# A change to a kernel

A Trainium2 kernel in Tile for eight cores. Each change is traced through the code before it is run; then its result is given, and at the end why.

## The inputs

From the reference program:

~~~python
kernel_name = 'mk_sandwich_d1_jaxref_r4_a225a8'
_drawn_inputs = setup_float32
def setup_float32(seed: int=0):
    np.random.seed(seed)
    _w = jnp.asarray
    def _L0_attn_setup():
        import jax, jax.numpy as jnp
        import numpy as np
        import math
        B, N, D, H = (8, 1024, 256, 16)
        DH = D // H
        key = jax.random.key(0)
        k1, k2, k3, k4 = jax.random.split(key, 4)
        s = 1.0 / math.sqrt(D)
        return {'x': jax.random.normal(k1, (B, N, D), dtype=jnp.float32), 'Wqk': jax.random.normal(k2, (D, D), dtype=jnp.float32) * s, 'Wv': jax.random.normal(k3, (D, D), dtype=jnp.float32) * s, 'Wo': jax.random.normal(k4, (D, D), dtype=jnp.float32) * s, 'tau': jnp.ones((H, 1, 1), dtype=jnp.float32)}
    _L0_attn_in = _L0_attn_setup()
    def _L0_ffn_setup():
        import jax, jax.numpy as jnp
        import numpy as np
        import math
        D_MODEL = 256
        D_FF = 1024
        NUM_EXPERTS = 8
        NUM_SHARED = 1
        E_ROUTED = NUM_EXPERTS - NUM_SHARED
        TOP_K = 2
        CAP_FACTOR = 1.25
        B, S = (4, 512)
        T = B * S
        CAPACITY = math.ceil(CAP_FACTOR * T * TOP_K / E_ROUTED)
        SHARED_SCALE = 1.0
        def _layernorm(x, g, b, eps=1e-05):
            mu = jnp.mean(x, axis=-1, keepdims=True)
            var = jnp.mean((x - mu) ** 2, axis=-1, keepdims=True)
            return (x - mu) * jax.lax.rsqrt(var + eps) * g + b
        key = jax.random.key(0)
        ks = jax.random.split(key, 10)
        s = 0.02
        return {'x': jax.random.normal(ks[0], (B, S, D_MODEL), dtype=jnp.float32), 'ln_g': jnp.ones((D_MODEL,), jnp.float32), 'ln_b': jnp.zeros((D_MODEL,), jnp.float32), 'Wr': jax.random.normal(ks[1], (D_MODEL, E_ROUTED), jnp.float32) * s, 'W1': jax.random.normal(ks[2], (E_ROUTED, D_MODEL, D_FF), jnp.float32) * s, 'W3': jax.random.normal(ks[3], (E_ROUTED, D_MODEL, D_FF), jnp.float32) * s, 'W2': jax.random.normal(ks[4], (E_ROUTED, D_FF, D_MODEL), jnp.float32) * s, 'W1s': jax.random.normal(ks[5], (D_MODEL, D_FF), jnp.float32) * s, 'W3s': jax.random.normal(ks[6], (D_MODEL, D_FF), jnp.float32) * s, 'W2s': jax.random.normal(ks[7], (D_FF, D_MODEL), jnp.float32) * s}
    _L0_ffn_in = _L0_ffn_setup()
    _d = {'L0_attn_x': _L0_attn_in['x'], 'L0_attn_Wqk': _L0_attn_in['Wqk'], 'L0_attn_Wv': _L0_attn_in['Wv'], 'L0_attn_Wo': _L0_attn_in['Wo'], 'L0_attn_tau': _L0_attn_in['tau'], 'L0_ffn_ln_g': _L0_ffn_in['ln_g'], 'L0_ffn_ln_b': _L0_ffn_in['ln_b'], 'L0_ffn_Wr': _L0_ffn_in['Wr'], 'L0_ffn_W1': _L0_ffn_in['W1'], 'L0_ffn_W3': _L0_ffn_in['W3'], 'L0_ffn_W2': _L0_ffn_in['W2'], 'L0_ffn_W1s': _L0_ffn_in['W1s'], 'L0_ffn_W3s': _L0_ffn_in['W3s'], 'L0_ffn_W2s': _L0_ffn_in['W2s']}
    _x0 = _d['L0_attn_x']
    _d['L0_attn_x'] = jax.random.normal(jax.random.fold_in(jax.random.key(0), 1), (4, 2048, 256), dtype=_x0.dtype)
    del _x0
    return _d
def setup_float32(seed=0):
    import zlib
    import numpy as np
    out = dict(_drawn_inputs(seed))
    spreads = {'L0_attn_tau': (1.0, 0.2), 'L0_ffn_ln_g': (1.0, 0.2), 'L0_ffn_ln_b': (0.0, 0.1)}
    factors = {}
    for name, (base, spread) in spreads.items():
        noise = np.random.default_rng([zlib.crc32(name.encode()), seed]).standard_normal(out[name].shape)
        drawn = base * np.exp(spread * noise) if base else spread * noise
        out[name] = jnp.asarray(drawn.astype(out[name].dtype))
    for name, factor in factors.items():
        out[name] = (out[name] * factor).astype(out[name].dtype)
    return out
def setup_inputs():
    return {k: jnp.asarray(v).astype(jnp.bfloat16) for k, v in setup_float32(0).items()}
~~~

## The kernel

This version passes the check below.

~~~python
import math
import numpy as np
import ml_dtypes
from concourse import mybir, bass
from concourse.libnrt import PhysicalAddress, get_dma_mask_from_physical, logical_to_physical_core_id
from concourse.kernels.custom_comms.operand import DstId, remote_transfer
BF = mybir.dt.bfloat16
F32 = mybir.dt.float32
ALU = mybir.AluOpType
ACT = mybir.ActivationFunctionType
AX = mybir.AxisListType
ENG = mybir.EngineType
NT = 8
E = 7
CAP = 732
EPS = 1e-5
ROW = 264
BIG = 16384
NONE = 8192
SLOTS = 128
PRE = 4
C2 = NT * E
def input_shard_spec():
    return {}
def _consts():
    bf = ml_dtypes.bfloat16
    I = np.eye(128, dtype=np.float32)
    J = np.ones((128, 128), np.float32)
    p = np.arange(128)
    tri = np.triu(J, 1)
    W = np.zeros((8, 128, 8, 128), np.float32)
    for pid in range(8):
        for r in range(8):
            W[pid, :, r] = tri - J + (I if r < pid else 0.0)
    cb = np.concatenate([I, -J / 256, I - J / 256, -J / 256, tri, J, p[:, None] // 16 == p[None, :] // 16, -BIG * I, tri - J + 1025 * I, -8 * J], axis=1).astype(bf)
    same = 0.5 * (p[:, None] // 16 == p[None, :] // 16).astype(np.float32)
    mask8 = (p[:, None] // 16 == np.arange(8)[None, :]).astype(np.float32)
    d16 = (p[:, None] % 16 == np.arange(16)[None, :]).astype(np.float32)
    rank = np.broadcast_to(np.arange(E, 0, -1, dtype=np.float32), (128, E))
    eps = np.broadcast_to(np.array([EPS, EPS * EPS, -0.5, -0.5], np.float32), (128, 4))
    cf = np.concatenate([same, mask8, d16, rank, eps, p[:, None] + 1.0], axis=1).astype(np.float32)
    return W.astype(bf).reshape(8, 128, 1024), cb, cf
def kernel(tc, ins, outs):
    nc = tc.nc
    V, G, A_, PE = nc.vector, nc.gpsimd, nc.scalar, nc.tensor
    x = ins["L0_attn_x"]
    out = outs[0]
    Wd, cbd, cfd = _consts()
    Wd = nc.inline_tensor(Wd, name="prefix_w")
    cbd = nc.inline_tensor(cbd, name="const_bf")
    cfd = nc.inline_tensor(cfd, name="const_f")
    A_.preload_act_table_set("natural_log_exp_and_others")
    pid = nc.sync.partition_id()
    xv = x.rearrange("b n d -> (b n) d").rearrange("(j p r) d -> p j (r d)", p=128, r=8)
    outv = out.rearrange("b n d -> (b n) d").rearrange("(j p r) d -> j p r d", p=128, r=8)
    def after(inst, prev):
        if prev is not None:
            tc.add_manual_dep(inst.ins, prev.ins.name, mybir.DependencyInfo(mybir.DependencyClass.Sync, mybir.DependencyReason.DATA), reason="order")
    with tc.sbuf_pool(name="const", bufs=1) as cp, tc.sbuf_pool(name="rot", bufs=2) as rot, tc.psum_pool(name="ps", bufs=7) as pp, tc.psum_pool(name="pw", bufs=1) as pw:
        def T(shape, dt, name):
            return cp.tile(shape, dt, name=name)
        def PS(shape, dt=F32):
            n = 1
            for s in shape[1:]:
                n *= s
            t = pp.tile([128, 512 if dt == F32 else 1024], dt, name="ps" if dt == F32 else "psb", tag="ps", uniquify=True)
            v = t[:, 0:n]
            if len(shape) == 3:
                v = v.rearrange("p (a b) -> p a b", a=shape[1])
            elif len(shape) == 4:
                v = v.rearrange("p (a b c) -> p a b c", a=shape[1], b=shape[2])
            return v
        wp_cm = tc.sbuf_pool(name="wexp", bufs=4)
        wp = wp_cm.__enter__()
        fr_cm = tc.sbuf_pool(name="front", bufs=1)
        fr = fr_cm.__enter__()
        def F(shape, dt, name):
            return fr.tile(shape, dt, name=name)
        xt = T([128, NT, 256], BF, "xt")
        for g in range(4):
            nc.sync.dma_start(out=xt[:, 2 * g:2 * g + 2, :], in_=xv[:, 2 * g:2 * g + 2, bass.ds(pid * 256, 256)])
        cb = T([128, 1280], BF, "cb")
        A_.dma_start(out=cb[:], in_=cbd.ap())
        ident, _, _, _, _, ones, same16, nbig, low, n8 = (cb[:, i * 128:(i + 1) * 128] for i in range(10))
        cen = [cb[:, 256:512], cb[:, 128:384]]
        def wload(eng, ap, k, name, pool=None):
            t = (pool or cp).tile([128, k, ap.shape[-1]], BF, name=name)
            return t, eng.dma_start(out=t[:], in_=ap.rearrange("(k p) f -> p k f", p=128))
        wqk, _ = wload(A_, ins["L0_attn_Wqk"], 2, "wqk", fr)
        cf = T([128, 164], F32, "cf")
        A_.dma_start(out=cf[:], in_=cfd.ap())
        same = cf[:, 0:128]
        nh2 = cf[:, 161:163]
        slot1 = cf[:, 163:164]
        mask8 = cf[:, 128:136]
        d16 = cf[:, 136:152]
        tier = cf[:, 152:159]
        eps1 = cf[:, 159:160]
        eps2 = cf[:, 160:161]
        wv, _ = wload(A_, ins["L0_attn_Wv"], 2, "wv", fr)
        wo, _ = wload(A_, ins["L0_attn_Wo"], 2, "wo", fr)
        wr, _ = wload(A_, ins["L0_ffn_Wr"], 2, "wr")
        taub = T([128, 2], BF, "taub")
        tau = ins["L0_attn_tau"]
        for blk in range(2):
            G.dma_start(out=taub[:, blk:blk + 1], in_=bass.AP(tau, 8 * blk, [[1, 8], [0, 16], [1, 1]]))
        gbb = T([128, 2, 2], BF, "gbb")
        G.dma_start(out=gbb[:, 0, :], in_=ins["L0_ffn_ln_g"].rearrange("(k p) -> p k", p=128))
        G.dma_start(out=gbb[:, 1, :], in_=ins["L0_ffn_ln_b"].rearrange("(k p) -> p k", p=128))
        bB = T([128, 2, 128], BF, "bB")
        G.tensor_copy(bB[:], gbb[:, 1, :, None].to_broadcast([128, 2, 128]))
        wpre = T([128, 1024], BF, "wpre")
        nc.sync.dma_start(out=wpre[:], in_=Wd.ap()[bass.ds(pid, 1)].rearrange("o p f -> (o p) f"))
        hhx = T([128, NT, ROW], BF, "hhx")
        hh = hhx[:, :, 0:256]
        w1s, _ = wload(nc.sync, ins["L0_ffn_W1s"], 2, "w1s")
        w3s, ld = wload(nc.sync, ins["L0_ffn_W3s"], 2, "w3s")
        w2s, ld2 = wload(nc.sync, ins["L0_ffn_W2s"], 8, "w2s")
        x1 = T([128, NT, 256], F32, "x1")
        hT = T([128, 2, 1024], BF, "hT")
        oh = T([128, E, 2, NT], BF, "oh")
        lg = T([128, NT, E], F32, "lg")
        allh = T([128, 8, 2 * C2], BF, "allh")
        D = F([128, 8, 16], F32, "D")
        allD = F([128, 8, 128], F32, "allD")
        tauf = T([128, 2], F32, "tauf")
        G.tensor_scalar(tauf[:], taub[:], 2.0 / math.sqrt(2048.0), None, ALU.mult)
        mtau = T([128, 2, 8], F32, "mtau")
        G.tensor_tensor(mtau[:], mask8[:, None, :].to_broadcast([128, 2, 8]), tauf[:, :, None].to_broadcast([128, 2, 8]), ALU.mult)
        gbf = T([128, 2, 2], F32, "gbf")
        xT = F([128, 2, 1024], BF, "xT")
        qk = F([128, NT, 256], BF, "qk")
        vT = F([128, 2, 1024], BF, "vT")
        st = T([128, NT, 6], F32, "st")
        mv = T([128, NT, 2], F32, "mv")
        rs = T([128, NT], F32, "rs")
        epv = T([128, NT], F32, "epv")
        def stats(g):
            for j in (2 * g, 2 * g + 1):
                V.bn_stats(st[:, j, :], xt[:, j, :])
                V.bn_aggr(mv[:, j, :], st[:, j, :])
        def rstd(h):
            s = slice(4 * h, 4 * h + 4)
            A_.activation(rs[:, s], mv[:, s, 1], ACT.Ln, bias=eps1)
            A_.activation(rs[:, s], rs[:, s], ACT.Exp, scale=-0.5)
        def xpose(g):
            tp = PS([128, 2, 2, 128], BF)
            for j in range(2):
                for k in range(2):
                    PE.transpose(tp[:, k, j, :], xt[:, 2 * g + j, k * 128:(k + 1) * 128], ident)
            A_.copy(xT[:, :, g * 256:(g + 1) * 256].rearrange("p k (j t) -> p k j t", j=2), tp)
        def centre(w, name, eng):
            wc = F([128, 2, 256], BF, name)
            ps = PS([128, 2, 256])
            for m in range(2):
                for k in range(2):
                    PE.matmul(ps[:, m, :], cen[k][:, m * 128:(m + 1) * 128], w[:, k, :], start=(k == 0), stop=(k == 1))
            eng(wc[:], ps)
            return wc
        def qproj(g):
            for j in (2 * g, 2 * g + 1):
                q = PS([128, 256])
                for k in range(2):
                    PE.matmul(q, xT[:, k, j * 128:(j + 1) * 128], wqc[:, k, :], start=(k == 0), stop=(k == 1))
                if j in (1, 3):
                    V.tensor_scalar(qk[:, j, :], q, rs[:, j:j + 1], None, ALU.mult)
                else:
                    A_.activation(qk[:, j, :], q, ACT.Copy, scale=rs[:, j:j + 1])
        prs = {}
        def gram(g):
            dt = PS([128, 2, 128])
            for blk in range(2):
                for t in range(2):
                    c = qk[:, 2 * g + t, blk * 128:(blk + 1) * 128]
                    PE.matmul(dt[:, blk, :], c, c, start=(t == 0), stop=(t == 1))
            prs[g] = rot.tile([128, 2, 8, 16], F32, name="prod")
            V.tensor_tensor(prs[g][:], dt.rearrange("p b (h e) -> p b h e", h=8),
                            mtau[:, :, :, None].to_broadcast([128, 2, 8, 16]), ALU.mult)
        def gred(g):
            V.tensor_reduce(D[:, 2 * g:2 * g + 2, :], prs[g][:].rearrange("p b h e -> p b e h"), AX.X, ALU.add)
        def warm(n):
            for _ in range(n):
                PE.matmul(wps[:], wz[:, 0:128], wz[:], start=True, stop=True)
        def xc(j):
            V.tensor_scalar(x1[:, j, :], xt[:, j, :], mv[:, j, 0:1], None, ALU.subtract)
        ms = tc.manual_schedule(engines={ENG.PE, ENG.Activation, ENG.DVE, ENG.Pool})
        ms.__enter__()
        wz = T([128, 512], BF, "wz")
        wps = pw.tile([128, 512], F32, name="wps")
        V.memset(wz[:], 0.0)
        warm(6)
        xr = T([128, E, ROW], BF, "xr")
        shw = T([128, NT, 256], BF, "shw")
        msk = T([128, E, 2 * NT], F32, "msk")
        msk2 = T([128, E, NT], F32, "msk2")
        for m in (msk, msk2):
            G.memset(m[:], 1.0)
            G.memset(m[:, :, 0:1], 0.0)
        G.memset(hhx[:, :, 256 + E:ROW], 0.0)
        G.memset(shw[:], 0.0)
        G.memset(xr[:], 0.0)
        tki = T([128, 1024], mybir.dt.int32, "tki")
        G.iota(tki[:], pattern=[[1, 1024]], base=-NONE, channel_multiplier=0)
        tok = T([128, 1024], F32, "tok")
        G.tensor_copy(tok[:], tki[:])
        slot = T([128, 1024], BF, "slot")
        G.tensor_copy(slot[:], slot1.to_broadcast([128, 1024]))
        wqc = centre(wqk, "wqc", A_.copy)
        for g in range(4):
            stats(g)
        xpose(0)
        xpose(1)
        rstd(0)
        xpose(2)
        qproj(0)
        xpose(3)
        rstd(1)
        qproj(1)
        gram(0)
        qproj(2)
        gram(1)
        gred(0)
        qproj(3)
        gram(2)
        gred(1)
        gram(3)
        gred(2)
        gred(3)
        G.tensor_scalar(gbf[:, 0], gbb[:, 0], (1.0 + EPS) ** -0.5, None, ALU.mult)
        G.tensor_copy(gbf[:, 1], gbb[:, 1])
        gwr = T([128, 2, E], F32, "gwr")
        for k in range(2):
            G.tensor_scalar(gwr[:, k, :], wr[:, k, :], gbf[:, 0, k:k + 1], None, ALU.mult)
        def split(src, name, n, psum=True):
            t = F([128, 2, 2, n], BF, name)
            if psum:
                f = F([128, 2, n], F32, name + "_f")
                A_.copy(f[:], src)
                src = f[:]
            G.tensor_copy(t[:, 0], src)
            G.tensor_tensor(t[:, 1], src, t[:, 0], ALU.subtract)
            return t
        gws = split(gwr[:], "gws", E, False)
        G.tensor_scalar(epv[:], mv[:, :, 1], EPS, EPS * EPS, ALU.mult, ALU.add)
        vxe = T([128, NT], F32, "vxe")
        G.tensor_scalar(vxe[:], mv[:, :, 1], EPS * EPS / (1.0 + EPS), None, ALU.add)
        with tc.collective(replica_groups=[list(range(8))], shared_outs=[allD[:]], sems=1) as cc:
            (recv,) = cc.sems
            cc.remote_dma_broadcast_einops(allD[:], D[:].rearrange("p a e -> p (a e)"), remote_sem=recv, repeat="R p f -> S p R f")
            for j in range(NT):
                xc(j)
            wvc = centre(wv, "wvc", A_.copy)
            woT = F([128, 2, 256], BF, "woT")
            tp = PS([128, 2, 256], BF)
            for dk in range(2):
                for ck in range(2):
                    PE.transpose(tp[:, dk, ck * 128:(ck + 1) * 128], wo[:, ck, dk * 128:(dk + 1) * 128], ident)
            A_.copy(woT[:], tp)
            ps = PS([128, 2, E])
            for m in range(2):
                for i in range(4):
                    PE.matmul(ps[:, m, :], cen[i % 2][:, m * 128:(m + 1) * 128], gws[:, i // 2, i % 2, :], start=(i == 0), stop=(i == 3))
            wrc = split(ps, "wrc", E)
            for n in range(2):
                for m in range(2):
                    vp = PS([128, 512])
                    for k in range(2):
                        PE.matmul(vp, wvc[:, k, m * 128:(m + 1) * 128], xT[:, k, n * 512:(n + 1) * 512], start=(k == 0), stop=(k == 1))
                    A_.copy(vT[:, m, n * 512:(n + 1) * 512], vp)
            ps = PS([128, 2, E])
            for ck in range(2):
                for i in range(4):
                    PE.matmul(ps[:, ck, :], woT[:, i % 2, ck * 128:(ck + 1) * 128], wrc[:, i // 2, i % 2, :], start=(i == 0), stop=(i == 3))
            Z = split(ps, "Z", E)
            woc = F([128, 2, 256], BF, "woc")
            ps = PS([128, 2, 256])
            for ck in range(2):
                for k in range(2):
                    PE.matmul(ps[:, ck, :], woT[:, k, ck * 128:(ck + 1) * 128], cen[k], start=(k == 0), stop=(k == 1))
            A_.copy(woc[:], ps)
            ps = PS([128, 2, 256])
            for ck in range(2):
                for k in range(2):
                    PE.matmul(ps[:, ck, :], wv[:, k, ck * 128:(ck + 1) * 128], cen[k], start=(k == 0), stop=(k == 1))
            cc.wait_inc(recv, 16, acquire=[allD[:]])
        dot = F([128, 8, 16], F32, "dot")
        red = V.tensor_reduce(dot[:].rearrange("p a e -> p (a e)"), allD[:].rearrange("p r f -> p f r"), AX.X, ALU.add)
        wvs = split(ps, "wvs", 256)
        w1, w3, w2 = [], [], []
        hist = [red, red]
        def wexp(e):
            for lst, nm, k in ((w1, "W1", 2), (w3, "W3", 2), (w2, "W2", 8)):
                t = wp.tile([128, k, 2048 // k], BF, name=nm.lower())
                d = nc.sync.dma_start(out=t[:], in_=ins["L0_ffn_" + nm][e].rearrange("(k p) f -> p k f", p=128))
                after(d, hist[-2])
                hist.append(d)
                lst.append(t)
        for e in range(4):
            wexp(e)
        dg = F([128, 8, 16], F32, "dg")
        V.tensor_tensor(dg[:], dot[:], d16[:, None, :].to_broadcast([128, 8, 16]), ALU.mult)
        q2e = PS([128, 128])
        PE.matmul(q2e, same, dg[:].rearrange("p a e -> p (a e)"), start=True, stop=True)
        xw = PS([128, NT, E])
        for j in range(NT):
            for i in range(4):
                PE.matmul(xw[:, j, :], xT[:, i % 2, j * 128:(j + 1) * 128], wrc[:, i // 2, i % 2, :], start=(i == 0), stop=(i == 3))
        lgx = T([128, NT, E], F32, "lgx")
        A_.copy(lgx[:], xw)
        bw = PS([128, E])
        for k in range(2):
            PE.matmul(bw, bB[:, k, :], wr[:, k, :], start=(k == 0), stop=(k == 1))
        bwr = T([128, E], F32, "bwr")
        A_.copy(bwr[:], bw)
        warm(4)
        l1 = F([128, 8, 16], F32, "l1")
        V.tensor_tensor(l1[:].rearrange("p a e -> p (a e)"), dot[:].rearrange("p a e -> p (a e)"), q2e, ALU.subtract)
        mx = T([128, 8], F32, "mx")
        V.tensor_reduce(mx[:], l1[:], AX.X, ALU.max)
        V.tensor_tensor(l1[:], l1[:], mx[:, :, None].to_broadcast([128, 8, 16]), ALU.subtract)
        A_.activation(l1[:], l1[:], ACT.Exp)
        A_.preload_act_table_set("silu_and_others")
        sm = T([128, 8], F32, "sm")
        V.tensor_reduce(sm[:], l1[:], AX.X, ALU.add)
        V.reciprocal(sm[:], sm[:])
        le = F([128, 8, 16], BF, "le")
        V.tensor_tensor(le[:], l1[:], sm[:, :, None].to_broadcast([128, 8, 16]), ALU.mult)
        A = F([128, 8, 8, 16], BF, "A")
        Al = F([128, 8, 8, 16], BF, "Al")
        T1 = F([128, 4, 2, 256], BF, "T1")
        ln = F([128, 8, 16], F32, "ln")
        G.tensor_tensor(ln[:], l1[:], sm[:, :, None].to_broadcast([128, 8, 16]), ALU.mult)
        G.tensor_tensor(ln[:], ln[:], le[:], ALU.subtract)
        for g in range(4):
            G.tensor_tensor(Al[:, 2 * g:2 * g + 2], ln[:, 2 * g:2 * g + 2, None, :].to_broadcast([128, 2, 8, 16]),
                            mask8[:, None, :, None].to_broadcast([128, 2, 8, 16]), ALU.mult)
        for g in range(4):
            V.tensor_tensor(A[:, 2 * g:2 * g + 2], le[:, 2 * g:2 * g + 2, None, :].to_broadcast([128, 2, 8, 16]),
                            same16.rearrange("p (h e) -> p h e", h=8)[:, None].to_broadcast([128, 2, 8, 16]), ALU.mult)
        def mix(g):
            t1 = PS([128, 2, 256])
            for blk in range(2):
                PE.matmul(t1[:, blk, :], A[:, 2 * g + blk].rearrange("p h e -> p (h e)"), woc[:, blk, :], start=True, stop=True)
            A_.copy(T1[:, g], t1)
        ssq = T([128, NT], F32, "ssq")
        cov = T([128, NT], F32, "cov")
        rsy = T([128, NT], F32, "rsy")
        vh = T([128, NT], F32, "vh")
        rsh = T([128, NT], F32, "rsh")
        gT = T([128, 8, 1024], BF, "gT")
        def h_a(g):
            ys = []
            for t in range(2):
                j = 2 * g + t
                y = PS([128, 256])
                for k in range(2):
                    PE.matmul(y, vT[:, k, j * 128:(j + 1) * 128], T1[:, g, k, :], start=(k == 0), stop=(k == 1))
                ys.append(y)
            def sq(t):
                j = 2 * g + t
                jk = rot.tile([128, 256], BF, name="jk")
                A_.activation(jk[:], ys[t], ACT.Square, scale=1.0 / 16.0, accum_out=ssq[:, j:j + 1])
            def cv(t):
                j = 2 * g + t
                jv = rot.tile([128, 256], BF, name="jv")
                V.scalar_tensor_tensor(jv[:], ys[t], 2.0 / 256.0, xt[:, j, :], ALU.mult, ALU.mult, accum_out=cov[:, j:j + 1])
            sq(0)
            cv(1)
            sq(1)
            cv(0)
            s = slice(2 * g, 2 * g + 2)
            V.tensor_tensor(rsy[:, s], ssq[:, s], epv[:, s], ALU.add)
            G.tensor_tensor(rsy[:, s], rsy[:, s], nh2, ALU.pow)
            return ys
        def h_b(g, y):
            js = (2 * g, 2 * g + 1)
            for j in js:
                V.scalar_tensor_tensor(vh[:, j:j + 1], rsy[:, j:j + 1], ssq[:, j:j + 1], cov[:, j:j + 1], ALU.mult, ALU.add)
            V.scalar_tensor_tensor(x1[:, js[0], :], y[0], rsy[:, js[0]:js[0] + 1], x1[:, js[0], :], ALU.mult, ALU.add)
            for j in js:
                V.scalar_tensor_tensor(vh[:, j:j + 1], vh[:, j:j + 1], rsy[:, j:j + 1], vxe[:, j:j + 1], ALU.mult, ALU.add)
            G.tensor_tensor(rsh[:, 2 * g:2 * g + 2], vh[:, 2 * g:2 * g + 2], nh2, ALU.pow)
            V.scalar_tensor_tensor(x1[:, js[1], :], y[1], rsy[:, js[1]:js[1] + 1], x1[:, js[1], :], ALU.mult, ALU.add)
        def h_h(g):
            for t in range(2):
                j = 2 * g + t
                if t:
                    V.tensor_scalar(hh[:, j, :], x1[:, j, :], rsh[:, j:j + 1], None, ALU.mult)
                else:
                    A_.activation(hh[:, j, :], x1[:, j, :], ACT.Copy, scale=rsh[:, j:j + 1])
        def h_c(g):
            tp = PS([128, 2, 256], BF)
            for k in range(2):
                for t in range(2):
                    PE.transpose(tp[:, k, t * 128:(t + 1) * 128], hh[:, 2 * g + t, k * 128:(k + 1) * 128], ident)
            s = slice(g * 256, (g + 1) * 256)
            for k in range(2):
                A_.activation(hT[:, k, s], tp[:, k, :], ACT.Identity, bias=gbf[:, 1, k:k + 1], scale=gbf[:, 0, k:k + 1])
        pend = {}
        def mm(n, m):
            a = PS([128, 512])
            b = PS([128, 512])
            for w, d in ((w1s, a), (w3s, b)):
                for k in range(2):
                    PE.matmul(d, w[:, k, m * 128:(m + 1) * 128], hT[:, k, n * 512:(n + 1) * 512], start=(k == 0), stop=(k == 1))
            pend[n, m] = [a, b]
        def silu(n, m):
            sa = rot.tile([128, 512], BF, name="sa", bufs=3)
            A_.activation(sa[:], pend[n, m][0], ACT.Silu)
            pend[n, m][0] = sa
        def shv(n, m):
            sa, b = pend.pop((n, m))
            V.tensor_tensor(gT[:, m, n * 512:(n + 1) * 512], sa[:], b, ALU.mult)
        def sh(n, m):
            mm(n, m)
            silu(n, m)
        def shared(n, m):
            sh(n, m)
            shv(n, m)
        def router_t():
            ps = PS([128, 2, 4, E])
            for g in range(4):
                for blk in range(2):
                    for i, (a, z) in enumerate(((A, 0), (A, 1), (Al, 0))):
                        PE.matmul(ps[:, blk, g, :], a[:, 2 * g + blk].rearrange("p h e -> p (h e)"), Z[:, z, blk, :], start=(i == 0), stop=(i == 2))
            return ps.rearrange("p k b e -> p k (b e)")
        def router_u(TZ):
            ps = PS([128, 2, 4 * E])
            for m in range(2):
                for i, (k, a, z) in enumerate(((0, 0, 0), (1, 0, 0), (0, 0, 1), (1, 0, 1), (0, 1, 0), (1, 1, 0))):
                    PE.matmul(ps[:, m, :], wvs[:, a, k, m * 128:(m + 1) * 128], TZ[:, z, k, :], start=(i == 0), stop=(i == 5))
            return ps
        def router_x(U):
            xu = PS([128, NT, E])
            for j in range(NT):
                b = j // 2
                for i in range(4):
                    PE.matmul(xu[:, j, :], xT[:, i % 2, j * 128:(j + 1) * 128], U[:, i // 2, i % 2, b * E:(b + 1) * E], start=(i == 0), stop=(i == 3))
            return xu
        bc = lambda v: v[:, :, None].to_broadcast([128, NT, E])
        ys = {}
        mix(0)
        mix(1)
        warm(2)
        ys[0] = h_a(0)
        mix(2)
        warm(2)
        ys[1] = h_a(1)
        mix(3)
        warm(2)
        h_b(0, ys[0])
        ys[2] = h_a(2)
        TZ = split(router_t(), "TZ", 4 * E)
        h_h(0)
        h_b(1, ys[1])
        ys[3] = h_a(3)
        h_c(0)
        h_h(1)
        h_b(2, ys[2])
        U = split(router_u(TZ), "U", 4 * E)
        h_c(1)
        h_h(2)
        h_b(3, ys[3])
        h_c(2)
        h_h(3)
        mm(0, 0)
        silu(0, 0)
        xu = router_x(U)
        h_c(3)
        mm(0, 1)
        shv(0, 0)
        V.tensor_tensor(lg[:], xu, bc(rsy), ALU.mult)
        silu(0, 1)
        V.tensor_tensor(lg[:], lg[:], lgx[:], ALU.add)
        shv(0, 1)
        V.tensor_tensor(lg[:], lg[:], bc(rsh), ALU.mult)
        V.tensor_tensor(lg[:], lg[:], bwr[:, None, :].to_broadcast([128, NT, E]), ALU.add)
        fr_cm.__exit__(None, None, None)
        lt_cm = tc.sbuf_pool(name="late", bufs=1)
        lt = lt_cm.__enter__()
        m1 = T([128, NT], F32, "m1")
        m2 = T([128, NT], F32, "m2")
        tt = T([128, NT, E], F32, "tt")
        tb = T([128, NT], F32, "tb")
        l2 = T([128, NT, E], F32, "l2")
        pje = lambda v: v.rearrange("p e j -> p j e")
        def top(src, mx, o):
            yield V.tensor_reduce(mx[:], src[:], AX.X, ALU.max)
            yield V.tensor_tensor(tt[:], src[:], bc(mx), ALU.is_equal)
            yield V.tensor_tensor(tt[:], tt[:], tier[:, None, :].to_broadcast([128, NT, E]), ALU.mult)
            yield V.tensor_reduce(tb[:], tt[:], AX.X, ALU.max)
            yield V.tensor_tensor(pje(o), tt[:], bc(tb), ALU.is_equal)
        def choose():
            yield from top(lg, m1, oh[:, :, 0, :])
            yield V.scalar_tensor_tensor(l2[:], pje(oh[:, :, 0, :]), -1e30, lg[:], ALU.mult, ALU.add)
            yield from top(l2, m2, oh[:, :, 1, :])
        ch = choose()
        for m in range(2, 6):
            shared(0, m)
            next(ch)
            next(ch)
        sh(0, 6)
        for _ in ch:
            pass
        shv(0, 6)
        with tc.collective(replica_groups=[list(range(8))], shared_outs=[allh[:]], sems=1) as cc:
            (recv,) = cc.sems
            cc.remote_dma_broadcast_einops(allh[:], oh[:].rearrange("p e c j -> p (e c j)"), remote_sem=recv, repeat="R p f -> S p R f")
            cc.wait_inc(recv, 16, acquire=[allh[:]])
        g1 = T([128, NT], F32, "g1")
        g2 = T([128, NT], F32, "g2")
        ga = T([128, NT, E], F32, "ga")
        gb = T([128, NT, E], F32, "gb")
        gate = hhx[:, :, 256:256 + E]
        G.tensor_tensor(g1[:], m1[:], m2[:], ALU.subtract)
        A_.activation(g1[:], g1[:], ACT.Tanh, scale=0.5)
        G.tensor_scalar(g2[:], g1[:], -0.5, 0.5, ALU.mult, ALU.add)
        G.tensor_scalar(g1[:], g1[:], 0.5, 0.5, ALU.mult, ALU.add)
        G.tensor_tensor(ga[:], pje(oh[:, :, 0, :]), bc(g1), ALU.mult)
        G.tensor_tensor(gb[:], pje(oh[:, :, 1, :]), bc(g2), ALU.mult)
        G.tensor_tensor(gate, ga[:], gb[:], ALU.add)
        hrow = nc.dram_tensor("hrow", [1024, ROW], BF).ap()
        G.dma_start(out=hrow.rearrange("(j p) c -> p j c", p=128), in_=hhx[:])
        shared(0, 7)
        shared(1, 0)
        sh(1, 1)
        P = PS([128, 2 * C2])
        tot = PS([128, 2 * C2])
        PE.matmul(P, nbig, oh[:].rearrange("p e c j -> p (e c j)"), start=True, stop=False)
        for r in range(8):
            PE.matmul(tot, ones, allh[:, r, :], start=(r == 0), stop=(r == 7))
        for r in range(8):
            PE.matmul(P, wpre[:, r * 128:(r + 1) * 128], allh[:, r, :], start=False, stop=(r == 7))
        inc = T([128, 2 * C2], F32, "inc")
        V.tensor_tensor_scan(inc[:], msk[:].rearrange("p e j -> p (e j)"), tot, 0.0, ALU.mult, ALU.subtract)
        K = T([128, E, 2, NT], BF, "K")
        V.scalar_tensor_tensor(K[:].rearrange("p e c j -> p (e c j)"), P, float(BIG - CAP), inc[:], ALU.add, ALU.is_lt)
        shv(1, 1)
        sh(1, 2)
        P2 = PS([128, E, NT])
        t2 = PS([128, E, NT])
        PE.matmul(P2, n8, ones[:, 0:C2].rearrange("p (e j) -> p e j", e=E), start=True, stop=False)
        for c in range(2):
            PE.matmul(t2, ones, K[:, :, c, :], start=(c == 0), stop=(c == 1))
        for c in range(2):
            PE.matmul(P2, low, K[:, :, c, :], start=False, stop=(c == 1))
        inc2 = T([128, E, NT], F32, "inc2")
        V.tensor_tensor_scan(inc2[:].rearrange("p e j -> p (e j)"), msk2[:].rearrange("p e j -> p (e j)"), t2.rearrange("p e j -> p (e j)"), 0.0, ALU.mult, ALU.add)
        scb = T([128, E, NT], BF, "scb")
        V.tensor_tensor(scb[:], P2, inc2[:], ALU.add)
        most = T([128, 1], mybir.dt.int32, "most")
        V.tensor_reduce(most[:], inc2[:, :, NT - 1], AX.X, ALU.max)
        shv(1, 2)
        sh(1, 3)
        xe = lt.tile([128, 2, E, 128], BF, name="xe")
        ye = lt.tile([128, E, 256], BF, name="ye")
        ST = lt.tile([128, E, 1024], BF, name="ST")
        rcv = lt.tile([128, NT, 8, 256], BF, name="rcv")
        idf = T([128, E, 2], F32, "idf")
        idx = T([128, E], mybir.dt.uint32, "idx")
        gs = T([128, E], F32, "gs")
        scw = {}
        scd = nc.dram_tensor("scd", [E, 1024], BF).ap()
        def spread():
            ps = PS([128, 128], BF)
            PE.transpose(ps[0:C2, :], scb[:].rearrange("p e j -> p (e j)"), ident)
            sct = T([C2, 128], BF, "sct")
            A_.copy(sct[:], ps[0:C2, :])
            nc.sync.dma_start(out=scd.rearrange("e (j p) -> (e j) p", p=128), in_=sct[:])
        def bload(e):
            scw[e] = rot.tile([128, 1024], BF, name="scw", bufs=4)
            nc.sync.dma_start(out=scw[e][:], in_=scd[e:e + 1, :].to_broadcast([128, 1024]))
        def find(e):
            jk = rot.tile([128, 1024], BF, name="jx", bufs=1)
            V.scalar_tensor_tensor(jk[:], scw[e][:], slot1, tok[:], ALU.is_equal, ALU.mult, accum_out=idf[:, e, 0:1])
            G.tensor_scalar(idx[:, e:e + 1], idf[:, e, 0:1], float(NONE), None, ALU.add)
            G.indirect_dma_start(out=xr[:, e, :], out_offset=None, in_=hrow, in_offset=bass.IndirectOffsetOnAxis(ap=idx[:, e:e + 1], axis=0),
                                 bounds_check=1023, oob_is_err=False)
        def bcast(e):
            scw[e] = rot.tile([128, 1024], BF, name="scw", bufs=4)
            for h in range(2):
                ps = PS([128, 512])
                c = slice(h * 512, h * 512 + 512)
                for j in range(4):
                    PE.matmul(ps[:, j * 128:(j + 1) * 128], scb[:, e, 4 * h + j:4 * h + j + 1].to_broadcast([128, 128]), ident, start=True, stop=True)
                jk = rot.tile([128, 1024], BF, name="jx", bufs=1)[:, c]
                V.scalar_tensor_tensor(jk, ps, slot1, tok[:, c], ALU.is_equal, ALU.mult, accum_out=idf[:, e, h:h + 1])
                A_.copy(scw[e][:, c], ps)
            G.tensor_scalar(idx[:, e:e + 1], idf[:, e, 0:1], idf[:, e, 1:2], float(NONE), ALU.add, ALU.add)
            G.indirect_dma_start(out=xr[:, e, :], out_offset=None, in_=hrow, in_offset=bass.IndirectOffsetOnAxis(ap=idx[:, e:e + 1], axis=0),
                                 bounds_check=1023, oob_is_err=False)
        def select(e):
            V.tensor_scalar(ST[:, e], scw[e][:], slot1, None, ALU.is_equal)
        def rows(e):
            tp = PS([128, 2, 128], BF)
            for k in range(2):
                PE.transpose(tp[:, k, :], xr[:, e, k * 128:(k + 1) * 128], ident)
            for k in range(2):
                A_.activation(xe[:, k, e, :], tp[:, k, :], ACT.Identity, bias=gbf[:, 1, k:k + 1], scale=gbf[:, 0, k:k + 1])
            G.tensor_copy(gs[:, e:e + 1], xr[:, e, 256 + e:257 + e])
        def shared_out(j, o, stop):
            for m in range(8):
                PE.matmul(o, gT[:, m, j * 128:(j + 1) * 128], w2s[:, m, :], start=(m == 0), stop=stop and m == 7)
        def pre(j):
            o = PS([128, 256])
            shared_out(j, o, True)
            A_.copy(shw[:, j, :], o)
        def up(e, h, ge):
            a = PS([128, 512])
            b = PS([128, 512])
            for w, d in ((w1, a), (w3, b)):
                for m in range(4):
                    for k in range(2):
                        PE.matmul(d[:, m * 128:(m + 1) * 128], w[e][:, k, (h * 4 + m) * 128:(h * 4 + m + 1) * 128], xe[:, k, e, :], start=(k == 0), stop=(k == 1))
            sa = rot.tile([128, 512], BF, name="sa", bufs=3)
            A_.activation(sa[:], a, ACT.Silu)
            V.tensor_tensor(ge[:, h * 4:h * 4 + 4, :].rearrange("p m s -> p (m s)"), sa[:], b, ALU.mult)
        def down(e, ge):
            yp = PS([128, 256])
            for m in range(8):
                PE.matmul(yp, ge[:, m, :], w2[e][:, m, :], start=(m == 0), stop=(m == 7))
            return A_.activation(ye[:, e, :], yp, ACT.Copy, scale=gs[:, e:e + 1])
        spread()
        bcast(0)
        shv(1, 3)
        for e in range(1, 4):
            bload(e)
        for m in range(4, 8):
            shared(1, m)
        select(0)
        bload(4)
        for e in (1, 2, 3):
            find(e)
            select(e)
            if e < 3:
                bload(e + 4)
        for j in range(PRE):
            if j == PRE - 1:
                rows(0)
            pre(2 * j + 1)
        over = nc.values_load(most[0:1, 0:1], min_val=0, max_val=1024) > SLOTS
        ges = {}
        for e in range(E):
            ges[e] = rot.tile([128, 8, 128], BF, name="ge")
            up(e, 0, ges[e])
            if e:
                last = down(e - 1, ges[e - 1])
            if e + 1 < E:
                rows(e + 1)
            up(e, 1, ges[e])
            if e == E - 1:
                A_.preload_act_table_set("natural_log_exp_and_others")
            if e + 4 < E:
                find(e + 4)
                select(e + 4)
            if 0 < e and e + 3 < E:
                wexp(e + 3)
        with tc.If(over):
            flat = rcv[:].rearrange("p j r d -> p (j r d)")
            A_.preload_act_table_set("silu_and_others")
            go = T([128, E, NT], F32, "go")
            goe = T([128, 1, NT], F32, "goe")
            V.tensor_scalar(go[:], scb[:], float(SLOTS), None, ALU.is_gt)
            V.tensor_tensor(go[:], go[:], gate.rearrange("p j e -> p e j"), ALU.mult)
            fw = [flat[:, i * 2048:(i + 1) * 2048].rearrange("p (k f) -> p k f", k=k) for i, k in ((0, 2), (1, 2), (2, 8))]
            fg = flat[:, 6144:14336].rearrange("p (m t) -> p m t", m=8)
            with tc.For_i(0, E, 1) as e:
                for t, nm, k in zip(fw, ("W1", "W3", "W2"), (2, 2, 8)):
                    nc.sync.dma_start(out=t, in_=ins["L0_ffn_" + nm][bass.ds(e, 1)].rearrange("o (k p) f -> p (o k) f", p=128))
                V.tensor_copy(goe[:], go[:, bass.ds(e, 1), :])
                for n in range(2):
                    for m in range(8):
                        ab = [PS([128, 512]), PS([128, 512])]
                        for w, d in zip(fw, ab):
                            for k in range(2):
                                PE.matmul(d, w[:, k, m * 128:(m + 1) * 128], hT[:, k, n * 512:(n + 1) * 512], start=(k == 0), stop=(k == 1))
                        sa = rot.tile([128, 512], BF, name="sa", bufs=3)
                        A_.activation(sa[:], ab[0], ACT.Silu)
                        V.tensor_tensor(fg[:, m, n * 512:(n + 1) * 512], sa[:], ab[1], ALU.mult)
                for j in range(NT):
                    o = PS([128, 256])
                    for m in range(8):
                        PE.matmul(o, fg[:, m, j * 128:(j + 1) * 128], fw[2][:, m, :], start=(m == 0), stop=(m == 7))
                    V.scalar_tensor_tensor(shw[:, j, :], o, goe[:, 0, j:j + 1], shw[:, j, :], ALU.mult, ALU.add)
            A_.preload_act_table_set("natural_log_exp_and_others")
        last = down(E - 1, ges[E - 1])
        recvb = [rcv[:, j] for j in range(NT)]
        sto = T([128, NT, 6], F32, "sto")
        mvo = T([128, NT, 2], F32, "mvo")
        rso = T([128, NT], F32, "rso")
        nmo = T([128, NT], F32, "nmo")
        def comb_a(j):
            c = slice(j, j + 1)
            o = PS([128, 256])
            if j % 2 == 0:
                shared_out(j, o, False)
            PE.matmul(o, ident, shw[:, j, :], start=(j % 2 == 1), stop=False)
            for e in range(E):
                PE.matmul(o, ST[:, e, j * 128:(j + 1) * 128], ye[:, e, :], start=False, stop=(e == E - 1))
            V.bn_stats(sto[:, j, :], o)
            V.bn_aggr(mvo[:, j, :], sto[:, j, :])
            A_.activation(rso[:, c], mvo[:, j, 1:2], ACT.Ln, bias=eps1)
            A_.activation(rso[:, c], rso[:, c], ACT.Exp, scale=-0.5)
            return o
        def comb_b(j, o):
            c = slice(j, j + 1)
            G.tensor_scalar(nmo[:, c], mvo[:, j, 0:1], rso[:, c], mv[:, j, 0:1], ALU.mult, ALU.subtract)
            t = rot.tile([128, 256], F32, name="t")
            V.scalar_tensor_tensor(t[:], o, rso[:, c], x1[:, j, :], ALU.mult, ALU.add)
            V.tensor_scalar(rcv[:, j, 0, :], t[:], nmo[:, c], None, ALU.subtract)
        with tc.collective(replica_groups=[list(range(8))], shared_outs=[rcv[:]], sems=NT) as cc:
            order = [1, 3, 5, 7, 0, 2, 4, 6]
            os = {order[0]: comb_a(order[0])}
            for g in range(4):
                for i in (2 * g, 2 * g + 1):
                    if i + 1 < NT:
                        os[order[i + 1]] = comb_a(order[i + 1])
                    comb_b(order[i], os.pop(order[i]))
                for arm in tc.SwitchCoreId([ENG.Pool], n=128):
                    rank = arm.logical % 8
                    ps = int(arm) % 128
                    pd = logical_to_physical_core_id(arm.logical - rank, arm.node_id_4, trn_type="TRN2")
                    mask = get_dma_mask_from_physical(ps, pd)
                    engs = [q for q in range(16) if mask >> q & 1][:8]
                    mask = sum(1 << q for q in engs)
                    pa = PhysicalAddress.from_phys(pd)
                    for j in order[2 * g:2 * g + 2] if rank else ():
                        cc.remote_dma_fused([remote_transfer(dst_ids=[DstId(rid=pa.rid, pnc=pa.pnc)], dma_engine_mask=mask,
                                                             remote_sem=cc.sems[j].sem, src=rcv[:, j, 0, :], dst=recvb[j][:, rank, :])])
                    if rank == 0:
                        if g == 0:
                            cc.wait_entry_barrier(synchronizes=[])
                        for j in order[2 * g:2 * g + 2]:
                            cc.wait_inc(cc.sems[j], 7 * len(engs), acquire=[recvb[j]])
                for j in order[2 * g:2 * g + 2]:
                    nc.sync.dma_start(out=outv[j], in_=recvb[j], cond=(pid < 1))
        ms.__exit__(None, None, None)
        lt_cm.__exit__(None, None, None)
        wp_cm.__exit__(None, None, None)
~~~

## The check

Each version is built for the chip and then run in the instruction-level simulator with its race detector on. The run must end, and the outputs must be finite and agree with the reference within bounds. A version can fail by a data race, a semaphore race, a deadlock, NaN or inf, wrong values, a read of memory that it has not written, or a refusal by the build. The simulator fills memory that was never written with NaN and refuses most reads of bytes that still belong to an earlier tile. Tile gives a tile its slot at its first write; tiles of one tag take their slots in the order in which the code first writes them, while other ready work may be reordered; a deadlock over slots is found when the kernel is built.

## Change 1, to the kernel above

~~~diff
--- before.py
+++ after.py
@@ -454,26 +454,28 @@
         h_h(0)
         h_b(1, ys[1])
         ys[3] = h_a(3)
+        U = split(router_u(TZ), "U", 4 * E)
         h_c(0)
+        warm(4)
         h_h(1)
         h_b(2, ys[2])
-        U = split(router_u(TZ), "U", 4 * E)
         h_c(1)
+        warm(1)
+        xu = router_x(U)
         h_h(2)
         h_b(3, ys[3])
-        h_c(2)
-        h_h(3)
         mm(0, 0)
         silu(0, 0)
-        xu = router_x(U)
+        h_h(3)
+        mm(0, 1)
+        V.tensor_tensor(lg[:], xu, bc(rsy), ALU.mult)
+        shv(0, 0)
+        V.tensor_tensor(lg[:], lg[:], lgx[:], ALU.add)
+        h_c(2)
+        silu(0, 1)
         h_c(3)
-        mm(0, 1)
-        shv(0, 0)
-        V.tensor_tensor(lg[:], xu, bc(rsy), ALU.mult)
-        silu(0, 1)
-        V.tensor_tensor(lg[:], lg[:], lgx[:], ALU.add)
+        V.tensor_tensor(lg[:], lg[:], bc(rsh), ALU.mult)
         shv(0, 1)
-        V.tensor_tensor(lg[:], lg[:], bc(rsh), ALU.mult)
         V.tensor_tensor(lg[:], lg[:], bwr[:, None, :].to_broadcast([128, NT, E]), ALU.add)
         fr_cm.__exit__(None, None, None)
         lt_cm = tc.sbuf_pool(name="late", bufs=1)
@@ -704,18 +706,25 @@
             return o
         def comb_b(j, o):
             c = slice(j, j + 1)
-            G.tensor_scalar(nmo[:, c], mvo[:, j, 0:1], rso[:, c], mv[:, j, 0:1], ALU.mult, ALU.subtract)
+            V.tensor_scalar(nmo[:, c], mvo[:, j, 0:1], rso[:, c], mv[:, j, 0:1], ALU.mult, ALU.subtract)
             t = rot.tile([128, 256], F32, name="t")
             V.scalar_tensor_tensor(t[:], o, rso[:, c], x1[:, j, :], ALU.mult, ALU.add)
             V.tensor_scalar(rcv[:, j, 0, :], t[:], nmo[:, c], None, ALU.subtract)
         with tc.collective(replica_groups=[list(range(8))], shared_outs=[rcv[:]], sems=NT) as cc:
             order = [1, 3, 5, 7, 0, 2, 4, 6]
-            os = {order[0]: comb_a(order[0])}
+            held = None
             for g in range(4):
-                for i in (2 * g, 2 * g + 1):
-                    if i + 1 < NT:
-                        os[order[i + 1]] = comb_a(order[i + 1])
-                    comb_b(order[i], os.pop(order[i]))
+                for j in order[2 * g:2 * g + 2]:
+                    o = comb_a(j)
+                    if held:
+                        comb_b(*held)
+                    held = j, o
+                    if g > 1:
+                        comb_b(*held)
+                        held = None
+                if g == 1:
+                    comb_b(*held)
+                    held = None
                 for arm in tc.SwitchCoreId([ENG.Pool], n=128):
                     rank = arm.logical % 8
                     ps = int(arm) % 128
~~~

### Trace

1. The hunks, in order.
- Hunk 1a: `U = split(router_u(TZ), "U", 4 * E)` moves before `h_c(0)`. It touches one "ps" PSUM tile and the front tiles `U` and `U_f`.
- Hunk 1b: `warm(4)` and `warm(1)` are added. They write `wps`, the single bank of pool "pw".
- Hunk 1c: `xu = router_x(U)` moves ahead of `h_h(2)`. `mm(0, 0)`, `silu(0, 0)` and `mm(0, 1)` move ahead of `h_c(2)` and `h_c(3)`. The `lg` operations and the `shv` calls are interleaved anew. This touches tag "ps" (7 slots), tag "sa" (3 slots), `lg`, `hT` and `gT`.
- Hunk 2a: `nmo` is computed by `V.tensor_scalar` instead of `G.tensor_scalar`.
- Hunk 2b: the `os` look-ahead becomes a `held` pair with conditional `comb_b` calls. This touches "ps", `t`, `nmo` and `rcv[:, j, 0, :]`, followed by the unchanged sends, waits and output DMAs.

2. Hunk 1a, operands. `router_u` reads `wvs` and `TZ`. `TZ` is made by `TZ = split(router_t(), "TZ", 4 * E)`, before `h_h(0)`, so it exists. `wvs` is made after the first collective. The PE waits for the Pool half of `TZ`, and that half depends only on an ACT copy of router_t's PSUM, which precedes everything moved. It closes.

3. Could the new order exhaust the 7 "ps" slots? Live tiles are counted in code order.
- At `router_u`: y of group 2 (2 tiles), y of group 3 (2), and its own, which makes 5. Groups 0 and 1 were consumed by `h_b(0)` and `h_b(1)`.
- At `h_c(0)`: the `router_u` tile has been copied by split's `A_.copy(f[:], src)`, so 4 + 1 = 5.
- At `h_c(1)`, after `h_b(2)`: 2 + 1 = 3.
- At `router_x`: y of group 3 and `xu`, 3.
- At `mm(0, 0)`, after `h_b(3)`: `xu`, a, b, 3.
- At `mm(0, 1)`: `silu(0, 0)` has read the first a, so `xu`, b, a', b', 4.
- At `h_c(2)`: `xu` was read by the `lg` multiply and b by `shv(0, 0)`, so a', b' and tp, 3.
- At `h_c(3)`: b' and tp, 2.

The maximum is 5 of 7, so no slot cycle arises here.

4. Does a moved matmul read `hT` too early? `mm(0, 0)` and `mm(0, 1)` read `hT[:, k, n * 512:(n + 1) * 512]` with n = 0, columns 0 to 511. `h_c(g)` writes `slice(g * 256, (g + 1) * 256)`, so columns 0 to 511 come from `h_c(0)` and `h_c(1)`, both of which precede. `h_c(2)` and `h_c(3)` fill columns 512 to 1023, first read by `shared(1, 0)` much later.

5. Do the per-engine orders form a cycle?
- On ACT: `U_f`, `h_c(0)`, `h_h(1)`, `h_c(1)`, `h_h(2)`, `silu(0,0)`, `h_h(3)`, `h_c(2)`, `silu(0,1)`, `h_c(3)`.
- On the PE: `router_u`, `h_c(0)`, `warm(4)`, `h_c(1)`, `warm(1)`, `router_x`, `mm(0,0)`, `mm(0,1)`, `h_c(2)`, `h_c(3)`.
- On DVE: `h_h(1)`, `h_b(2)`, `h_h(2)`, `h_b(3)`, `h_h(3)`, `lg`, `shv(0,0)`, `lg`, `lg`, `shv(0,1)`, `lg`.

Every dependency points backwards in code. `h_h(3)` needs `rsh` of group 3, from `h_b(3)` just above. `silu(0, 0)` needs only `mm(0, 0)`. `shv(0, 1)` follows `silu(0, 1)`. No cycle is found.

6. Are the `lg` values unchanged? The order of the four operations is still `xu * rsy`, `+ lgx`, `* rsh`, `+ bwr`. All of `rsy` is written by `h_a(3)`, and all of `rsh` by `h_b(3)`, both before. `U`'s last reader `router_x` stands before `fr_cm.__exit__`. Values are unchanged.

7. `warm` writes only `wps` with `start=True`, from `wz`, which is memset to 0. Its pool holds one tile that no other code uses, so it clears no other group's bits (the Trainium skill's PSUM page limits a zero region to one bank and the quadrants written). It closes.

8. Hunk 2a, legality. On VectorE the input `mvo[:, j, 0:1]` and the two pointer scalars `rso[:, c]` and `mv[:, j, 0:1]` are all F32 SBUF `[128, 1]`, and both scalars share a dtype, as the Trainium skill's VectorE page requires. The result is read two DVE instructions later. That page warns that same-engine read-after-write needs ordering, which the framework's dependency tracking emits. The operands start on partition 0, so quadrants agree.

9. Hunk 2b by hand, with `order = [1, 3, 5, 7, 0, 2, 4, 6]`.
- g = 0, j = 1: `comb_a(1)`; `held` is None; `held = (1, o)`; `g > 1` is false.
- g = 0, j = 3: `comb_a(3)`; `comb_b(1)` runs; `held = (3, o)`; `g > 1` is false.
- End of g = 0: `if g == 1:` is false, so `comb_b(3)` has not been issued.
- The switch arms for g = 0 then run `for j in order[2 * g:2 * g + 2]`, that is j = 1 and j = 3, with `src=rcv[:, j, 0, :]`.

Who has written `rcv[:, 3, 0, :]` at that point?

10. The writers of `rcv` are searched. `V.tensor_scalar(rcv[:, j, 0, :], t[:], nmo[:, c], None, ALU.subtract)` for j = 3 comes only at g = 1, j = 5, after the g = 0 sends. The remote writes land in `recvb[j][:, rank, :]` with rank at least 1, on rank 0, so they never fill slice 0.

The remaining writer is the `tc.If(over)` block. Slice 3 starts at element 3 * 2048 = 6144, which is the start of `fg = flat[:, 6144:14336]`, so that block would write there.

11. Is the If taken? `over` asks whether the busiest expert on this core keeps more than `SLOTS` = 128 rows. The cap is 732 per expert over eight cores. The prefix `W` ranks a token tile by tile and interleaves partitions and cores, so about 732 / 8 = 92 rows fall on each core. The exact routing cannot be formed by hand, but 128 is well above 92, so the branch is expected not to run. If it did run, the bytes would hold an FFN intermediate and the result would be wrong anyway.

12. Could dependency tracking delay the send until `comb_b(3)`? Dependencies follow the traced order. The send is traced before `comb_b(3)`, so the later write waits for the earlier read, not the reverse. The send on ranks 1 to 7 therefore reads bytes of `rcv` that this tile has not written. `rcv` lies in pool "late", opened after pool "front" closed, so the bytes hold front data or never-written fill. On rank 0, `nc.sync.dma_start(out=outv[j], in_=recvb[j], cond=(pid < 1))` for j = 3 is likewise traced before its own slice 0 is written.

13. The remaining trips.
- g = 1, j = 5: `comb_b(3)`, held 5. j = 7: `comb_b(5)`, held 7; then `g == 1` flushes 7. The sends of 5 and 7 are sound.
- g = 2: `comb_a(0)`, `held` None, `comb_b(0)` at once; then 2 likewise.
- g = 3: 4 and 6 likewise.

At most two `o` tiles are live, so there is no slot trouble. Semaphore counts stay at `7 * len(engs)` per j with one send per rank, so nothing hangs. Only j = 3 is wrong.

14. Weighing. The first hunk closes on operands, slots and engine order. The second leaves `comb_b(3)` unissued when group 0 is sent, on every schedule, because the flush is tied to `g == 1` while the sends of g = 0 include j = 3. With the overflow branch not taken, the first symptom is a DMA read of `rcv[:, 3, 0, :]` before any write to it, which the simulator refuses. Should that read pass silently, NaN or wrong values would appear in the output instead. The forecast is an unwritten read.

Verdict before the run: it reads memory that it has not written, or goes out of bounds (chance of passing: 3 in 100).

### Result

The version read memory that it had not written, or went out of bounds.

~~~text
concourse.bass_interp.WorkerFailure: Worker process crashed during simulation: 2 (exit code 1), 4 (exit code 1), 6 (exit code 1), 7 (exit code 1), 8 (exit code 1)
Worker 2 raised RuntimeError: Attempt to read data for sbuf tensor rcv_938 (id: 142) accessed memory that's potentially conflicting with
- Al_497 (line 78, id: 84)
(The other workers' errors are in this exception's `raised`, and on stderr.)
~~~

## Trying a fix

Steps 9 to 12 found this: the first sends read slice 3 of `rcv_938` (id 142) unwritten, so its bytes still belong to front tile `Al_497` (line 78, id 84), as worker 2 reports. Each group must flush `held` before its sends; `if g == 1:` skips group 0.

~~~diff
--- before.py
+++ after.py
@@ -723,5 +723,5 @@
                         comb_b(*held)
                         held = None
-                if g == 1:
+                if held:
                     comb_b(*held)
                     held = None
~~~

Groups 0 and 1 now each issue their second `comb_b` before the switch, and groups 2 and 3 reach the test with `held` equal to None. Every sent slice then has its writer traced first. At most two `o` tiles are live, and the semaphore totals are untouched. The remaining risk is a second fault in the reordered front part that the early read hid; its slots and operand order were counted and close, so a pass is likely. Chance of passing: 90 in 100.

The patched version passed the check.

The run confirms that flushing whatever is held before each group's sends cures the fault; it was not run on a chip. The patch gives up one overlap: `comb_b(3)` now precedes `comb_a(5)`, where the change had it follow. The needed order is only that `comb_b(3)` precede the first group's sends. The other group ends need no mending. The front reorder and the VectorE `nmo` passed only together with the repaired tail, so neither is proven alone.

## Why change 1 failed

The deciding rule is that dependencies follow the traced order, by which Tile orders the accesses to a tile: a read issued before its producer cannot wait for it. In the kernel before the change, both `comb_b` calls of a group preceded its arms.

A chip would be harmed (not run): ranks 1 to 7 would send stale bytes for j = 3, and rank 0 would store its own slice 0 before it is written.

The trace in hindsight. Steps 9 and 10 decided it: the g = 0 trip and the search for writers of `rcv[:, 3, 0, :]` hold. The recounts hold: 3 * 2048 = 6144, at most 5 of 7 "ps" slots at `router_u`, two live `o` tiles in the tail. Step 11 rested on an estimate, 732 / 8 being 91.5 rows against 128, since the routing cannot be formed by hand. The conflict with `Al` supports it for worker 2: the overflow block would have written those bytes, so it likely did not run there. The patched version keeps the first hunk unchanged, so the closures in steps 2 to 7 agree with its pass.

To carry over. When a loop that produces and then sends in groups is software-pipelined by one item, list for each group which items are still held at the point of the send, the first group included. A group whose send comes while one of its items is still held sends that item unwritten.
